# A change to a kernel

A Trainium2 kernel in raw Bass. Each change is traced through the code before it is run; then its result is given, and at the end why.

## The inputs

From the reference program:

~~~python
kernel_name = 'mk_macaron_d2_jaxref_r8_463be0'
~~~

The reference program's inputs, by name, type and shape:

~~~text
L0_attn_x: float32 [1, 1024, 512]
L0_attn_bv_q: float32 [4, 128]
L0_attn_bv_k: float32 [4, 128]
L0_attn_bv_v: float32 [4, 128]
L0_ffn_Wq: float32 [64, 512]
L0_ffn_Wr: float32 [48, 64]
L0_ffn_aux_keys: float32 [128, 64]
L0_ffn_aux_values: float32 [128, 512]
L0_ffn_Wvd: float32 [32, 512]
L0_ffn_Wvu: float32 [512, 32]
L0_ffn_Wu1: float32 [128, 512]
L0_ffn_bu1: float32 [128]
L0_ffn_Wu2: float32 [1, 128]
L0_ffn_bu2: float32 [1]
L0_ffn_gate_w1: float32 []
L0_ffn_gate_bias: float32 []
L0_ffn_log_rel: float32 [128]
L1_attn_wq: float32 [512, 512]
L1_attn_wk: float32 [512, 512]
L1_attn_wv: float32 [512, 512]
L1_attn_wo: float32 [512, 512]
L1_ffn_gate_w: float32 [8, 512]
L1_ffn_w1: float32 [8, 800, 512]
L1_ffn_w2: float32 [8, 512, 800]
L1_ffn_w3: float32 [8, 800, 512]
~~~

## The kernel

This version passes the check below. Parts that the changes do not touch are left out, as marked.

~~~python
from contextlib import ExitStack
import numpy as np
import concourse.bass as bass
from concourse import mybir
ALU = mybir.AluOpType
ACT = mybir.ActivationFunctionType
AX = mybir.AxisListType
F32 = mybir.dt.float32
BF16 = mybir.dt.bfloat16
U32 = mybir.dt.uint32
P = 128
T, D = 1024, 512
NT = T // P
C = D // P
HT_ = T // 2
BOT, RDIM, NSLOT, VB = 64, 48, 128, 32
NH0 = 4
NH1, HD1 = 32, 16
GH = 4
NG = NH1 // GH
SLOTS = 6
KS = SLOTS * HD1
VC = HD1 + 1
HP = HD1 // 2
QRING = 4
NE, FF, TOPK = 8, 800, 2
SR = 32
NSTR = P // SR
NSTEP = -(-((T * TOPK + NE * (SR - 1)) // SR) // NSTR)
NBLK = NSTEP * NSTR
FH = FF // 2
FC = FF // P
FR = FF - FC * P
EPS = 1e-5
NEG = -1.0e30
HOLE = -3.0e38
PSUM_F = 512
def macaron_program(nc, A, out, stages=6):
    ctx = ExitStack()
    with ctx:
        def sb(name, shape, dt=F32):
            return ctx.enter_context(nc.sbuf_tensor(name, shape, dt))
        def sem(name):
            return ctx.enter_context(nc.semaphore(name))
        X = sb("X", [P, NT, D])
        HH = sb("HH", [P, NT * D + C * T])
# ... lines 47 to 49 left out
        identb = sb("identb", [P, P], BF16)
        mask_ts = sb("mask_ts", [P, P], BF16)
        mask_st = sb("mask_st", [P, P], BF16)
# ... lines 53 to 69 left out
        STAT = sb("STAT", [P, NT, 6])
        MV = sb("MV", [P, NT, 2])
        RS = sb("RS", [P, NT])
        VE = sb("VE", [P, NT])
        MH = sb("MH", [P, NT])
# ... lines 75 to 81 left out
        MK = sb("MK", [BOT + 1, 2 * NSLOT])
        U = sb("U", [NSLOT, D])
        QKB = sb("QKB", [P, NH0])
        VBR = sb("VBR", [P, D])
        gateT = sb("gateT", [P, C, SR])
        ARENA_F = 36000
# ... lines 88 to 90 left out
            def take(shape, dt=F32, parts=P):
                n = int(np.prod(shape))
                words = n if dt in (F32, U32) else (n + 1) // 2
                ap = arena[0:parts, at[0]:at[0] + words]
                at[0] += words
                assert at[0] <= ARENA_F, at[0]
                if dt != F32:
                    ap = ap.bitcast(dt)
                if len(shape) > 1:
                    names = "abcdefg"[:len(shape)]
                    ap = ap.rearrange(f"p ({' '.join(names)}) -> p {' '.join(names)}",
                                      **{k: v for k, v in zip(names, shape)})
                return ap
            return take
        PS = ctx.enter_context(nc.psum_tensor("PS", [P, 8, PSUM_F], F32))
        s_xin = [sem(f"s_xin{i}") for i in range(NT)]
        s_x = sem("s_x")
# ... lines 108 to 116 left out
        def S(name):
            if name not in sems:
                sems[name] = sem(name)
            return sems[name]
        counts = {"dve": 0, "act": 0, "pool": 0}
        def chain(eng, key, s):
            def link(ins):
                counts[key] += 1
                ins.then_inc(s, 1)
                eng.wait_ge(s, counts[key])
                return ins
            return link
        def end_stage(eng, k, engines=4):
            eng.drain().then_inc(stage_end, 1)
            eng.wait_ge(stage_end, engines * (k + 1))
        SL = ["ffn0", "attn0", "ffn0", "moe", "attn1", "moe"][:stages]
        SECOND = 8800
# ... lines 134 to 148 left out
        CSR = arena[0:2 * NT, SECOND - P:SECOND]
# ... lines 150 to 152 left out
        HS = [(H1, HT1), (H1, HT1), (H2, HT2), (H2, HT2), (H1, HT1), (H1, HT1)]
        FB = [(0, 1), (2, 3), (0, 1), (2, 3), (2, 3), (2, 3)]
        take = carve()
        gT = take([T])
        MSK = take([NT, NSLOT])
        ATT = take([NT, NSLOT])
        EW = take([NT, NSLOT])
        EWT = take([NT, P])
        M8 = take([NT, 8])
        NMX = take([NT])
        SM = take([NT])
        VH, LV, NORM, SGL, UN, GT, GM, RSM, XA, XO = (take([NT]) for _ in range(10))
        ML = take([1])
        qT = arena[0:BOT + 1, SECOND - P - T:SECOND - P]
        take = carve()
        HST = take([C, T])
# ... lines 169 to 171 left out
        XB = take([2, D])
        XBT = take([2, C, P])
        AC = take([FF])
        ACT_T = take([2, FC, P])
        ACT_R = take([4, SR])
        YB = take([2, D])
# ... lines 178 to 180 left out
        for j in (2, 0, 1):
# ... lines 182 to 184 left out
            if j == 0:
                YT = held[:, 0:TOPK * NT * D].rearrange("p (a b d) -> p a b d", a=NT, b=TOPK)
# ... lines 187 to 189 left out
        GE = xbt[:, 0:NT * TOPK * (NSTEP + 1)].rearrange("p (a b) -> p a b", b=NSTEP + 1)
        at = 2 * D + 2 * C * P
        OHL = arena[:, at:at + NT * TOPK * P // 2].bitcast(BF16).rearrange("p (a b) -> p a b", b=P)
        yb = YB.rearrange("p u d -> p (u d)").bitcast(BF16)
        OHH = yb[:, 0:3 * NT * TOPK * NSTEP].rearrange("p (a n b) -> p a n b", n=3, b=NSTEP)
        RT = sb("RT", [P, 1160])
# ... lines 196 to 211 left out
        WT = rtake([NT, 2])
        FALL = rtake([NT])
        LESS = rtake([NT])
        DEN = rtake([NT])
        OH = rtake([NT, 2, NE])
        MM = rtake([NT + 1, NE], BF16)
        NB32 = rtake([NE, T // SR])
        NBK = rtake([NE])
        BB = rtake([NE])
        BASE = rtake([NE])
        POSE = rtake([NT, NE])
        POSK = rtake([NT, 2, NE])
        POSF = rtake([NT, 2])
        STREAM, ROW, STEP = (rtake([NT * TOPK]) for _ in range(3))
        LOW = rtake([NT * TOPK], BF16)
        CUTS = rtake([NT * TOPK, NSTR - 1])
        FOUND = rtake([3, NSTEP])
        HOLES = rtake([NSTEP])
        FROM = rtake([NSTEP])
        TO = rtake([NSTEP])
        GIDX = rtake([NSTEP], U32)
        SIDX = rtake([NSTEP], U32)
        EBC = rtake([2, NE])
        EBF = rtake([2])
        EBP = rtake([2])
        EBX = rtake([1], U32)
        HD = nc.dram_tensor("h_scratch", [T, D], F32, kind="Internal").ap()
        YS = nc.dram_tensor("y_scratch", [1 + TOPK * T + NBLK * SR, D], F32, kind="Internal").ap()
        take = carve()
        CS = take([2, T])
        RO = take([2, 2, HT_])
        PARTS = take([2, 6, HT_], BF16)
        REC = take([4 * GH])
        MST = take([T], BF16)
        MP = take([2, GH, NT])
        NM = take([NT, GH])
        M3 = take([NT, GH, 3], BF16)
        WQKV = take([3, C, D])
        TR = take([2, HT_])
        QT = take([QRING, GH, T], BF16)
        KT = take([QRING, GH, T], BF16)
        VAW = NH1 * VC + (32 - VC)
        VA = take([NT, VAW])
        WRAW = arena[:, 26464:26464 + 2 * C * D].rearrange("p (n c d) -> p n c d", n=2, c=C)
        PB = WQKV.rearrange("p n c d -> p (n c d)").rearrange("p (a h t) -> p a h t", a=3, h=GH)
        WO = CS.rearrange("p n t -> p (n t)").rearrange("p (c d) -> p c d", c=C)
        OT = HT1[:, 0, :].rearrange("p (a t) -> p a t", a=2)
        MASKW = U[:].bitcast(BF16)
        OTM = H1
        OTT = HT1
        CSD = nc.dram_tensor("cs_scratch", [1, 2 * T], F32, kind="Internal").ap()
        SPD = nc.dram_tensor("split_scratch", [2, 2, 6, P, T], BF16, kind="Internal").ap()
        block = ctx.enter_context(nc.Block())
        def cols(J, i):
            return max(J * HT_, i * P), (J + 1) * HT_
        STEPS0 = [(J, h, i) for J in range(2) for h in range(NH0) for i in range(4 * J + 4)]
        TURN_AT0 = {STEPS0.index((1, 1, 3)): 0, STEPS0.index((1, 1, 5)): 1,
                    STEPS0.index((1, 1, 7)): 2, STEPS0.index((1, 2, 1)): 3}
        PRE_LOADS = [(wrT, "wrT"), (keysT, "keysT"), (valuesT, "valuesT"), (wvdT, "wvdT"), (wr, "wr"), (wvuT, "wvuT")]
        LATE_LOADS = [(wu2T, "ffn_wu2T"), (headsel, "headsel"), (identb, "identb"), (mask_st, "mask_st"),
                      (mask_ts, "mask_ts"), (tri, "tri")]
        def whole(t):
            return t if isinstance(t, bass.AP) else t[:]
# ... lines 275 to 310 left out
        def dve_init(eng, link):
            eng.memset(gateT[:], 0.0).then_inc(S("s_gate0"), 1)
            eng.memset(ones[:], 1.0)
            eng.memset(meanw[:], 1.0 / T).then_inc(S("s_meanw"), 1)
            def x_in(i):
                eng.wait_ge(s_xin[i], 16)
                eng.sem_inc(s_x, 1)
            dve_front(eng, link, 0, x_in)
# ... lines 319 to 347 left out
        def pe_init(eng):
            eng.wait_ge(S("s_ident"), 16)
            for i in range(4):
                pe_front(eng, 0, i)
            eng.wait_ge(S("s_prein"), 16 * len(PRE_LOADS))
            for c in range(C):
                mm = eng.matmul(PS[0:VB, 5, 0:NSLOT], wvdT[:, c, :], valuesT[:, c, :], start=(c == 0), stop=(c == C - 1))
# ... lines 355 to 363 left out
        def pe_binds(eng):
            eng.wait_ge(S("s_pre2c"), 1)
            eng.wait_ge(S("s_binds"), 1)
            eng.wait_ge(S("s_late"), 16 * len(LATE_LOADS))
            for h in range(NH0):
                mm = eng.matmul(PS[:, 6, h * P:(h + 1) * P], headsel[:, h, :], b_hard[:, 2, :], start=True, stop=True)
            eng.transpose(PS[:, 5, 0:NH0], b_qk, ident[0:NH0, 0:NH0])
            eng.wait_ge(S("s_small"), 16)
            eng.transpose(PS[0:2 * NT, 5, P:2 * P], small[:, 16:32], ident[:]).then_inc(S("s_bindp"), 1)
        def act_binds(eng):
            eng.wait_ge(S("s_bindp"), 1)
            eng.copy(VBR[:], PS[:, 6, :])
            eng.copy(QKB[:], PS[:, 5, 0:NH0])
            eng.copy(CSR, PS[0:2 * NT, 5, P:2 * P]).then_inc(S("s_csr"), 1)
        def instance(k):
            return SL[:k].count(SL[k])
        BEHIND = [3, 3, 3, 3, 2, 2]
        def dve_front(eng, link, k, update):
            lag = BEHIND[k]
            for n in range(NT + lag):
                if n < NT:
                    update(n)
                if 0 <= n - 1 < NT:
                    eng.wait_ge(s_x, NT * k + n)
                    eng.bn_stats(STAT[:, n - 1, :], X[:, n - 1, :]).then_inc(s_stat, 1)
                if 0 <= n - lag < NT:
# ... lines 390 to 401 left out
        def pool_front(eng, link, k, n=1):
            for j in range(0, NT, n):
                eng.wait_ge(s_moments, NT * k + j + n)
                link(eng.tensor_scalar(VE[:, j:j + n], MV[:, j:j + n, 1], EPS, None, ALU.add))
                eng.tensor_tensor(RS[:, j:j + n], VE[:, j:j + n], MH[:, j:j + n], ALU.pow).then_inc(s_rstd, n)
        def top_bank(k, i):
            return ((7, 4), (6, 7))[instance(k)][i % 2]
# ... lines 409 to 421 left out
        def dve_top(eng, link, k, i):
            f = instance(k)
            eng.wait_ge(S("s_lgt"), NT * f + i + 1)
            scores = PS[:, top_bank(k, i), 0:NE]
            link(eng.max(V8[:, i, :], scores))
            eng.max_index(I8[:, i, :], V8[:, i, :], scores).then_inc(S("s_top"), 1)
        def pe_front(eng, k, i):
            eng.wait_ge(s_h, NT * k + i + 1)
            if i >= 2:
                eng.wait_ge(s_ht, NT * k + i - 1)
            for c in range(C):
                tr = eng.transpose(PS[:, FB[k][i % 2], c * P:(c + 1) * P], HS[k][0][:, i, c * P:(c + 1) * P], ident[:])
            tr.then_inc(s_tr, 1)
            if SL[k] == "ffn0" and i == 4:
                eng.wait_ge(s_ht, NT * k + 4)
                pe_u(eng, k, 0, range(C))
        def act_front(eng, k, i):
            eng.wait_ge(s_tr, NT * k + i + 1)
            eng.copy(HS[k][1][:, :, i * P:(i + 1) * P],
                     PS[:, FB[k][i % 2], :].rearrange("p (c t) -> p c t", c=C)).then_inc(s_ht, 1)
        def pe_u(eng, k, J, pieces):
            for c in pieces:
                mm = eng.matmul(PS[:, 3 + J, :], wu1T[:, c, :], HS[k][1][:, c, J * HT_:(J + 1) * HT_],
                                start=(c == 0), stop=(c == C - 1))
            if c == C - 1:
                mm.then_inc(S("s_u"), 1)
        def scores_of(i):
            return PS[:, (0, 1, 5, 6)[i // 2], i % 2 * 2 * NSLOT:(i % 2 + 1) * 2 * NSLOT]
        AUX = (0, 1, 5, 6)
        def pe_ffn0(eng, k, f):
# ... lines 452 to 460 left out
            def scores(J):
                eng.wait_ge(S("s_qc"), 2 * f + J + 1)
                for i in range(4 * J, 4 * J + 4):
                    mm = eng.matmul(scores_of(i), qT[:, i * P:(i + 1) * P], MK[:], start=True, stop=True)
                mm.then_inc(S("s_sc"), 1)
# ... lines 466 to 478 left out
            if f == 0:
                eng.wait_ge(S("s_csr"), 1)
                eng.wait_ge(S("s_late"), 16 * len(LATE_LOADS))
            scores(1)
            for i in range(NT):
                eng.wait_ge(S("s_g"), 2 * f + i // 4 + 1)
                mm = eng.matmul(PS[:, 7, i:i + 1], gT[:, i * P:(i + 1) * P], wu2T[:], start=True, stop=True)
            mm.then_inc(S("s_lrn"), 1)
            def turn(i):
                eng.wait_ge(S("s_ew"), NT * f + i + 1)
                tr = eng.transpose(PS[:, 3 + i // 4, (i % 4) * P:(i % 4 + 1) * P], EW[:, i, :], ident[:])
                if i % 4 == 3:
                    tr.then_inc(S("s_ewt"), 1)
            def mix(i):
                eng.wait_ge(S("s_ewc"), 2 * f + i // 4 + 1)
                if i < 4:
                    eng.wait_ge(S("s_nmx"), 2 * f + i // 2 + 1)
                else:
                    eng.wait_ge(s_x, NT * (k + 1) + i - 3)
                eng.matmul(PS[:, AUX[i % 4], :], EWT[:, i, :], U[:], start=True, stop=True).then_inc(S("s_aux"), 1)
            for i in range(4):
# ... lines 500 to 517 left out
        def act_gelu(eng, f, J):
            eng.wait_ge(S("s_small"), 16)
            eng.wait_ge(S("s_u"), 2 * f + J + 1)
            eng.activation(gT[:, J * HT_:(J + 1) * HT_], PS[:, 3 + J, :], ACT.Gelu_apprx_tanh, bias=bu1).then_inc(S("s_g"), 1)
        def act_ffn0(eng, link, k, f):
            eng.wait_ge(S("s_vh"), f + 1)
# ... lines 524 to 531 left out
            def weigh(J):
                eng.wait_ge(S("s_nmx"), 2 * f + J + 1)
                for i in range(4 * J, 4 * J + 4):
                    eng.activation(EW[:, i, :], ATT[:, i, :], ACT.Exp, bias=NMX[:, i:i + 1],
                                   accum_out=SM[:, i:i + 1]).then_inc(S("s_ew"), 1)
            def turned(J):
                eng.wait_ge(S("s_ewt"), 2 * f + J + 1)
                eng.copy(EWT[:, 4 * J:4 * J + 4, :], PS[:, 3 + J, :].rearrange("p (a t) -> p a t", a=4)).then_inc(S("s_ewc"), 1)
# ... lines 540 to 550 left out
        def dve_ffn0(eng, link, k, f):
# ... lines 552 to 558 left out
            for J in range(2):
                eng.tensor_copy(qT[0:BOT, J * HT_:(J + 1) * HT_], PS[BOT * J:BOT * J + BOT, 2, :]).then_inc(S("s_qc"), 1)
            eng.wait_ge(S("s_ml"), f + 1)
            link(eng.tensor_reduce(ML, PS[:, 2, 0:NT], AX.X, ALU.add))
# ... lines 563 to 566 left out
            def choose(J):
                eng.wait_ge(S("s_sc"), 2 * f + J + 1)
                for i in range(4 * J, 4 * J + 4):
                    ins = eng.max(M8[:, i, :], scores_of(i)[:, 0:NSLOT])
                link(ins)
                for i in range(4 * J, 4 * J + 4):
                    ins = eng.match_replace(MSK[:, i, :], M8[:, i, :], scores_of(i)[:, 0:NSLOT], HOLE)
                link(ins)
            def mask(J):
                four = slice(4 * J, 4 * J + 4)
                link(eng.tensor_scalar(MSK[:, four, :], MSK[:, four, :], HOLE / 3, NEG, ALU.is_gt, ALU.mult))
                for i in range(4 * J, 4 * J + 4):
                    ins = eng.tensor_tensor_reduce(ATT[:, i, :], scores_of(i)[:, NSLOT:2 * NSLOT], MSK[:, i, :], 1.0, HOLE,
                                                   ALU.add, ALU.max, NMX[:, i:i + 1])
                link(ins)
                eng.tensor_scalar(NMX[:, four], NMX[:, four], -1.0, None, ALU.mult).then_inc(S("s_nmx"), 1)
            def gate(J):
                four = slice(4 * J, 4 * J + 4)
                eng.wait_ge(S("s_ew"), NT * f + 4 * J + 4)
                link(eng.reciprocal(RSM[:, four], SM[:, four]))
                link(eng.scalar_tensor_tensor(GM[:, four], UN[:, four], 0.5, RSM[:, four], ALU.mult, ALU.mult))
# ... lines 588 to 600 left out
            def add_mix(i):
                if i == 4:
                    gate(1)
                eng.wait_ge(S("s_aux"), NT * f + i + 1)
                eng.wait_ge(S("s_xh"), NT * f + i + 1)
                eng.scalar_tensor_tensor(X[:, i, :], PS[:, AUX[i % 4], :], GM[:, i:i + 1], X[:, i, :],
                                         ALU.mult, ALU.add).then_inc(s_x, 1)
            dve_front(eng, link, k + 1, add_mix)
        LAG0 = 2
# ... lines 610 to 658 left out
        def dve_attn0(eng, link, k):
# ... lines 660 to 666 left out
            def add_head(J, h):
                g = NH0 * J + h
                tiles = slice(4 * J, 4 * J + 4)
                eng.wait_ge(S("s_av0"), sum(4 * a + 4 for a, _ in [(a, b) for a in range(2) for b in range(NH0)][:g + 1]))
                vb = VBR[:, h * P:(h + 1) * P].unsqueeze(1).broadcast_to([P, 4, P])
                eng.tensor_tensor(OV0[:, g % 2, :].rearrange("p (a d) -> p a d", a=4),
                                  PS[:, 6 + g % 2, :].rearrange("p (a d) -> p a d", a=4), vb,
                                  ALU.mult).then_inc(S("s_o0c"), 1)
                eng.wait_ge(S("s_o0c"), g + 1)
                xs = X[:, tiles, h * P:(h + 1) * P]
                return eng.tensor_tensor(xs, xs, OV0[:, g % 2, :].rearrange("p (a d) -> p a d", a=4), ALU.add)
            def moments(J):
                eng.wait_ge(s_x, NT * (k + 1) + 4 * J + 4)
                for j in (2 * J, 2 * J + 1):
                    for i in (2 * j, 2 * j + 1):
                        eng.bn_stats(STAT[:, i, :], X[:, i, :]).then_inc(s_stat, 1)
                    eng.wait_ge(s_stat, NT * (k + 1) + 2 * j + 2)
                    for i in (2 * j, 2 * j + 1):
                        ins = eng.bn_aggr(MV[:, i, :], STAT[:, i, :])
                    ins.then_inc(s_moments, 2)
            def normal(J):
                for i in range(4 * J, 4 * J + 4):
                    if i % 2 == 0:
                        eng.wait_ge(s_rstd, NT * (k + 1) + i + 2)
                    eng.tensor_scalar(h_out[:, i, :], X[:, i, :], MV[:, i, 0:1], RS[:, i:i + 1],
                                      ALU.subtract, ALU.mult).then_inc(s_h, 1)
            for h in range(NH0):
                ins = add_head(0, h)
            ins.then_inc(s_x, 4)
            moments(0)
            add_head(1, 0)
            normal(0)
            for h in range(1, NH0):
                ins = add_head(1, h)
            ins.then_inc(s_x, 4)
            moments(1)
            normal(1)
# ... lines 704 to 708 left out
        LOADS = NSTEP + 1
# ... lines 710 to 714 left out
        def paired(p):
            return p < NSTEP - 2
        def y_done(p):
            return p + 2 if paired(p) and p % 2 == 0 else p + 1
        def last_rows(p, j):
            r = (j + p % 2) % NSTR
            return slice(SR * r, SR * r + SR)
        def up_in(eng, j, a, e, cond=None):
            eng.dma_start(W13[j][:, a].rearrange("p m c f -> p m (c f)"),
                          A["w13"][e, :, :, 2 * a:2 * a + 2].rearrange("e p m c f -> p (e m) (c f)"),
                          cond=cond).then_inc(w13_in[a], 16)
        def down_in(eng, j, e, cond=None):
            at = 0
            for part in W2A[j]:
                n = part.shape[1]
                eng.dma_start(part.rearrange("p c d -> p (c d)"),
                              A["w2a"][e, :, at:at + n].rearrange("e p c d -> p (e c d)"),
                              cond=cond).then_inc(w2_in, 16)
                at += n
        def tail_in(eng, p, j, e):
            eng.dma_start(W2B[p % 2][last_rows(p, j)], A["w2b"][e].rearrange("e p d -> p (e d)")).then_inc(w2b_in[p % 2], 16)
        def guess(j):
            return slice(2 * j, 2 * j + 1)
        def guess_in(eng, f, j):
            for a in range(2):
                up_in(eng, j, a, guess(j))
            down_in(eng, j, guess(j))
        def sp_moe(eng, k, f):
# ... lines 743 to 787 left out
            if f == 0:
                eng.wait_ge(S("s_csd"), 16)
                eng.dma_start(CS.rearrange("p n t -> p (n t)"), CSD.broadcast_to([P, 2 * T])).then_inc(S("s_cs"), 16)
        def rows_back(eng, i, j):
            eng.dma_start(YT[:, i, j, :], YS[1 + j * T + i * P:1 + j * T + (i + 1) * P, :]).then_inc(yl_in[i], 16)
        def pool_moe(eng, link, k, f):
            def gather(p):
                u = p % 2
                if p == 2:
                    eng.wait_ge(S("s_xturn"), f + 1)
                elif p > 2 or f == 1:
                    eng.wait_ge(S("m_xt"), (NSTEP - 1) * f + max(p - 2, 0))
                eng.indirect_dma_start(XB[:, u, :], None, HD[:, :],
                                       bass.IndirectOffsetOnAxis(ap=GIDX[:, p:p + 1], axis=0)).then_inc(xg_in[u], 16)
# ... lines 802 to 806 left out
            def scatter(p):
                eng.wait_ge(S("m_yc"), NSTEP * f + p + 1)
                eng.indirect_dma_start(YS[:, :], bass.IndirectOffsetOnAxis(ap=SIDX[:, p:p + 1], axis=0),
                                       YB[:, p % 2, :], None).then_inc(y_out[p % 2], 16)
# ... lines 811 to 813 left out
                    scatter(p - 5)
                    scatter(p - 4)
            for p in range(NSTEP - 4, NSTEP):
                scatter(p)
            if f == 0:
                pool_front(eng, link, k + 1)
        def pe_moe(eng, k, f):
            eng.wait_ge(S("s_mm"), f + 1)
            ranks = PS[:, 4, 0:(NT + 1) * NE].rearrange("p (a e) -> p a e", e=NE)
            eng.matmul(ranks, trib[:], MM, start=True, stop=False, skip_group_check=True)
            for i in range(NT):
                mm = eng.matmul(ranks[:, i + 1:NT + 1], onesb[:], MM[:, i:i + 1, :].broadcast_to([P, NT - i, NE]),
                                start=False, stop=(i == NT - 1), skip_group_check=True)
            mm.then_inc(S("s_rank"), 1)
            eng.wait_ge(S("s_low"), f + 1)
            first, *others = [m for t in (1, 0) for m in range(t, NT * TOPK, TOPK)]
            for m in (first, *others):
                n = 3 if m % TOPK == 1 else 2
                mm = eng.matmul(PS[:, 5, 0:n * NSTEP], OHL[:, m, :], OHH[:, m, 0:n].rearrange("p n b -> p (n b)"),
                                start=(m == first), stop=(m == others[-1]), skip_group_check=True)
            mm.then_inc(S("s_inv"), 1)
            eng.wait_ge(xg_in[0], 16 * (NSTEP // 2 * f + 1))
            for c in range(C):
                tr = eng.transpose(PS[:, 6, c * P:(c + 1) * P], XB[:, 0, c * P:(c + 1) * P], ident[:])
            tr.then_inc(S("s_xturn"), 1)
            def up(p):
                G, u = NSTEP * f + p, p % 2
                if p == 0:
                    eng.wait_ge(S("m_xfirst"), f + 1)
                else:
                    eng.wait_ge(S("m_xt"), (NSTEP - 1) * f + p)
                if G > 0:
# ... lines 846 to 860 left out
            def down(p):
# ... lines 862 to 877 left out
                for j in range(NSTR):
                    for q in ends:
                        rows = last_rows(q, j)
                        mm = eng.matmul(PS[SR * j:SR * j + SR, 4 + q % 2, :], ACT_R[rows, (NSTEP * f + q) % 4, :],
                                        W2B[q % 2][rows, :], start=False, stop=True, skip_group_check=True)
                mm.then_inc(S("m_y"), len(ends))
            for p in range(NSTEP):
                up(p)
# ... lines 886 to 892 left out
        def act_moe(eng, link, k, f):
            eng.wait_ge(S("s_fall"), f + 1)
            eng.activation(LESS, FALL, ACT.Exp).then_inc(S("s_less"), 1)
            eng.wait_ge(S("s_xturn"), f + 1)
            eng.copy(XBT[:, 0], PS[:, 6, :].rearrange("p (c t) -> p c t", c=C)).then_inc(S("m_xfirst"), 1)
            for p in range(NSTEP + 1):
                G = NSTEP * f + p
# ... lines 900 to 927 left out
        def dve_moe(eng, link, k, f):
            if f == 0:
                eng.wait_ge(S("s_late"), 16 * len(LATE_LOADS))
                eng.memset(MM[:, NT, :], 0.0)
                eng.memset(onesb[:], 1.0)
# ... lines 933 to 979 left out
            link(eng.tensor_tensor(EBP[:, 1:2], EBF[:, 0:1], EBP[:, 0:1], ALU.not_equal))
            eng.scalar_tensor_tensor(EBX, EBP[:, 1:2], float(NE), EBF[:, 0:1], ALU.mult, ALU.add).then_inc(S("s_eb"), 1)
            eng.tensor_tensor(FALL, V8[:, :, 1], V8[:, :, 0], ALU.subtract).then_inc(S("s_fall"), 1)
            eng.wait_ge(S("s_inv"), f + 1)
# ... lines 984 to 995 left out
            def turn_rows(p):
                G, u = NSTEP * f + p, p % 2
                eng.wait_ge(xg_in[u], 16 * (NSTEP // 2 * f + p // 2 + 1))
                if G >= 2:
                    eng.wait_ge(S("m_h"), 2 * G - 2)
                for a in range(NSTR):
                    for b in range(NSTR):
                        src = XB[SR * a:SR * a + SR, u, :].rearrange("p (c f) -> p c f", c=C)
                        tr = eng.transpose(XBT[SR * b:SR * b + SR, u, :, SR * a:SR * a + SR], src[:, :, SR * b:SR * b + SR])
                tr.then_inc(S("m_xt"), 1)
            def product(G, hf):
                eng.wait_ge(S("m_sg"), 2 * G + hf + 1)
                half = AC[:, hf * FH:(hf + 1) * FH]
                eng.tensor_tensor(half, half, PS[:, 2 * hf + 1, 0:FH], ALU.mult).then_inc(S("m_act"), 1)
# ... lines 1010 to 1025 left out
            def add_rows(i):
                eng.wait_ge(yl_in[i], 16 * TOPK * (f + 1))
                link(eng.scalar_tensor_tensor(X[:, i, :], YT[:, i, 0, :], WT[:, i, 0:1], X[:, i, :], ALU.mult, ALU.add))
                eng.scalar_tensor_tensor(X[:, i, :], YT[:, i, 1, :], WT[:, i, 1:2], X[:, i, :],
                                         ALU.mult, ALU.add).then_inc(s_x, 1)
            if f == 0:
                dve_front(eng, link, k + 1, add_rows)
# ... lines 1033 to 1035 left out
        QSLOT = (0, 0, 1, 1, 0, 2)
        KSLOT = (0, 1, 0, 1, 2, 0)
        SCALE1 = HD1 ** -0.5
        WORK = [("qk", 1, 0, 0), ("qk", 0, 0, 0), ("qk", 1, 0, 1), ("qk", 0, 0, 1),
                ("qk", 1, 1, 0), ("qk", 0, 1, 0), ("qk", 1, 1, 1), ("qk", 0, 1, 1),
                ("v", 0), ("v", 1), ("v", 2), ("v", 3), ("v", 4), ("v", 5), ("v", 6), ("v", 7)]
        QK_AT = [w for w, it in enumerate(WORK) if it[0] == "qk"]
        STEPS1 = [(J, i) for J in range(2) for i in range(4 * J + 4)]
        LEAD1 = 1.25
        def plan_attn1():
            def project(w):
                return [("pm", w, j) for j in range(8 if WORK[w][0] == "qk" else 4)]
            def split(r):
                return [("r1", r), ("p3", r), ("sw", r)]
            plan = []
            for w in range(8):
                plan += project(w) + [("rope", w)] + (split(w - 1) if w >= 1 else [])
                if w == 4:
                    plan.append(("ld", 0))
                if w == 6:
                    plan.append(("ld", 1))
            plan += split(7)
            maxima = []
            for g in range(NG):
                at = 0.0
                for h in range(GH):
                    for i in range(NT):
                        at += i + 2
                        maxima.append((g - LEAD1 + at / (44.0 * GH), ("max", g, h, i)))
                maxima.append((g + 1 - LEAD1, ("shift", g)))
                maxima.append((g + 1 - LEAD1 + 0.08, ("mtr", g)))
            others = []
            for g in range(NG):
                at = 0.0
                for n, (J, i) in enumerate(STEPS1):
                    lo, hi = cols(J, i)
                    for h in range(GH):
                        at += 1 + (hi - lo) / P
                        others.append((g + at / (48.0 * GH), ("exp", g, J, i, h)))
                    if n >= 1:
                        others.append((g + at / (48.0 * GH), ("av", g) + STEPS1[n - 1]))
                    if n == 4:
                        others.append((g + at / (48.0 * GH), ("oc", g, 0)))
                others.append((g + 1 + 2e-3, ("av", g, 1, 7)))
                others.append((g + 1 + 2e-3, ("oc", g, 1)))
                others.append((g + 0.5, ("turn", g, 0)))
                others.append((g + 1.06, ("turn", g, 1)))
                if g + QRING < NG:
                    others.append((g + 1 + 2e-3, ("ld", g + QRING)))
            for w in range(8, 16):
                at = (w - 8) * LEAD1 / 8 - LEAD1
                others += [(at + LEAD1 / 8 * j / 4, u) for j, u in enumerate(project(w))]
                others.append((at + LEAD1 / 8 * 0.99, ("vc", w - 8)))
            both = sorted(maxima + others, key=lambda u: u[0])
            return plan + [u for _, u in both]
        PLAN1 = plan_attn1()
        RING1 = [u for u in PLAN1 if u[0] in ("max", "mtr", "turn")]
        RING_AT = {u: m for m, u in enumerate(RING1)}
        RING_BANK, RING_FREE = {}, {}
        def lay_ring():
            held, at = [0] * 4, 0
            for m, u in enumerate(RING1):
                n = 1 if u[0] == "max" and u[3] < 4 else 2
                if n == 2 and at % 2:
                    at += 1
                banks = [(at + j) % 4 for j in range(n)]
                RING_BANK[u], RING_FREE[u] = banks[0], max(held[b] for b in banks)
                for b in banks:
                    held[b] = m + 1
                at += n
        lay_ring()
        def numbered():
            seen = {}
            for unit in PLAN1:
                n = seen.get(unit[0], 0)
                seen[unit[0]] = n + 1
                yield unit, n
        def ring(u):
            return RING_BANK[u]
        def done_before(w, kind):
            return sum(it[0] == kind for it in WORK[:w])
        def qk_of(w):
            return WORK[w][1:]
        def restack(eng, x, g):
            dst, slots = ((QT, QSLOT), (KT, KSLOT))[x]
            rows = SPD[x][g // 4].rearrange("(a r) (f h) t -> a (r f) h t", r=2, f=HP)
            n = 3 if g == 1 else 1
            at = g % QRING
            for s in range(SLOTS):
                eng.dma_start(dst[s * HD1:(s + 1) * HD1, at:at + n].rearrange("p g h t -> p (g h) t"),
                              rows[slots[s], :, at * GH:(at + n) * GH]).then_inc(S(f"s_ld{at}"), 16)
        def restacked(g):
            at = min(g, 1) if g < QRING else g % QRING
            return S(f"s_ld{at}"), 32 * SLOTS * (1 if g < QRING or at >= 2 else 2)
        def sp_attn1_weights(eng):
            eng.wait_ge(S("m_y"), NSTEP)
            for n in (1, 0):
                eng.dma_start(WRAW[:, n], A["wqkv"][:, n]).then_inc(S("s_wraw"), 16)
            eng.dma_start(WQKV[:, 2], A["wqkv"][:, 2]).then_inc(S("s_wv"), 16)
        def act_attn1_weights(eng):
            eng.wait_ge(S("s_wraw"), 32)
            for n in (1, 0):
                for c in range(C):
                    for half in range(2):
                        cols2 = slice(half * 256, (half + 1) * 256)
                        ins = eng.copy(WQKV[:, n, c, cols2].rearrange("p (two f h) -> p two f h", two=2, f=HP),
                                       WRAW[:, n, c, cols2].rearrange("p (h f two) -> p two f h", f=HP, two=2))
            ins.then_inc(S("s_wqk"), 1)
        def sp_attn1(eng, k):
            eng.wait_ge(stage_end, 4 * k)
            eng.wait_ge(S("s_one3"), 1)
            eng.dma_start(KT[KS:KS + 3].rearrange("p r h t -> p (r h) t"),
                          MST[0:3].unsqueeze(1).broadcast_to([3, QRING * GH, T])).then_inc(S("s_kones"), 16)
            for u, n in numbered():
                if u[0] == "sw":
# ... lines 1151 to 1153 left out
                    eng.dma_start(SPD[x][half, :, :, J * HT_:(J + 1) * HT_].rearrange("a p t -> p a t"),
                                  PARTS[:, r % 2]).then_inc(S(f"s_pw{r % 2}"), 16)
                elif u[0] == "ld":
                    g = u[1]
                    half = g // 4
                    for b in range(2):
                        eng.wait_ge(S(f"s_pw{b}"), 32 * (half + 1))
                    if g >= QRING:
                        eng.wait_ge(S("s_av"), 12 * (g - QRING + 1))
                    restack(eng, 1, g)
                    restack(eng, 0, g)
                    if g == QRING:
                        eng.wait_ge(S("s_rope"), len(QK_AT))
                        eng.dma_start(WO, A["wo"]).then_inc(S("s_wo"), 16)
                elif u[0] == "mtr":
                    g = u[1]
                    eng.wait_ge(S("s_md"), RING_AT[u] + 1)
                    if g >= QRING:
                        eng.wait_ge(S("s_av"), 12 * (g - QRING + 1))
                    for h in range(GH):
                        eng.dma_start(QT[KS:KS + 3, g % QRING, h, :], MST[3 * h:3 * h + 3, :]).then_inc(S("s_mr"), 16)
            eng.wait_ge(S("s_av"), 12 * NG)
            for j in range(3):
                guess_in(eng, 1, j)
        def pool_attn1(eng, link, k):
            eng.memset(VA[:, :, 0:NH1 * VC].rearrange("p a (h c) -> p a h c", c=VC)[:, :, :, HD1:VC], 1.0)
            eng.memset(VA[:, :, NH1 * VC:VAW], 1.0).then_inc(S("s_va1"), 1)
            eng.wait_ge(S("s_va1"), 1)
            for r in range(len(QK_AT)):
                eng.wait_ge(S("s_rope"), r + 1)
                eng.tensor_tensor(RO[:, r % 2, 0, :], RO[:, r % 2, 0, :], TR[:, 0, :], ALU.subtract)
                eng.tensor_tensor(RO[:, r % 2, 1, :], RO[:, r % 2, 1, :], TR[:, 1, :], ALU.add).then_inc(S("s_radd"), 1)
            pool_front(eng, link, k + 1)
        def pe_project(eng, k, w, j):
            at = 4 + 2 * (w % 2)
            if j == 0 and w >= 2:
                eng.wait_ge(S("s_rope"), done_before(w - 1, "qk"))
                if done_before(w - 1, "v"):
                    eng.wait_ge(S("s_vc"), done_before(w - 1, "v"))
            if WORK[w][0] == "qk":
                x, half, J = qk_of(w)
                par, c = j // C, j % C
                first = half * 256 + par * P
                mm = eng.matmul(PS[:, at + par, :], WQKV[:, x, c, first:first + P], HS[k][1][:, c, J * HT_:(J + 1) * HT_],
                                start=(c == 0), stop=(c == C - 1))
                last = j == 2 * C - 1
            else:
                i = WORK[w][1]
                mm = eng.matmul(PS[:, at, :], HS[k][1][:, j, i * P:(i + 1) * P], WQKV[:, 2, j, :],
                                start=(j == 0), stop=(j == C - 1))
                last = j == C - 1
            if last:
                mm.then_inc(S("s_proj"), 1)
        EARLY1 = 2
        def pe_front_attn1(eng, k):
            for i in range(4):
                pe_front(eng, k, i)
            eng.wait_ge(S("s_wqk"), 1)
            eng.wait_ge(S("s_wv"), 16)
            eng.wait_ge(s_ht, NT * k + 4)
            eng.wait_ge(S("m_yc"), NSTEP)
            for w in range(EARLY1):
                for j in range(2 * C):
                    pe_project(eng, k, w, j)
                pe_front(eng, k, 4 + 2 * w)
                pe_front(eng, k, 5 + 2 * w)
        def pe_attn1(eng, k):
            eng.wait_ge(s_ht, NT * k + NT)
            for u, n in numbered():
# ... lines 1223 to 1238 left out
                elif kind == "mtr":
                    g = u[1]
                    eng.wait_ge(S("s_m3"), g + 1)
                    for i in range(NT):
                        tr = eng.transpose(PS[0:3 * GH, ring(u), :].bitcast(BF16)[:, i * P:(i + 1) * P],
                                           M3[:, i].rearrange("p h k -> p (h k)"), identb[:])
                    tr.then_inc(S("s_mf"), 1)
                elif kind == "exp":
                    g, J, i, h = u[1:]
                    slot = g % QRING
                    lo, hi = cols(J, i)
                    if n == 0:
                        eng.wait_ge(S("s_kones"), 16)
                        eng.wait_ge(S("s_rope"), len(QK_AT))
                        eng.wait_ge(S("s_vc"), NT)
                    if J == 0 and i == 0 and h == 0:
                        eng.wait_ge(S("s_mr"), 16 * GH * (g + 1))
                    if n >= 3:
                        eng.wait_ge(S("s_p"), n - 2)
                    bank = PS[:, 4 + n % 3, :]
                    diag = i >= 4 * J
                    mm = eng.matmul(bank[:, 0:hi - lo], KT[0:KS + 3, slot, h, i * P:(i + 1) * P],
                                    QT[0:KS + 3, slot, h, lo:hi], start=True, stop=not diag, skip_group_check=True)
                    if diag:
                        mm = eng.matmul(bank[:, 0:P], identb[:], mask_st[:], start=False, stop=True,
                                        skip_group_check=True)
                    mm.then_inc(S("s_st"), 1)
                elif kind == "av":
                    g, J, i = u[1:]
                    lo, hi = cols(J, i)
                    eng.wait_ge(S("s_p"), GH * (n + 1))
                    if i == 0 and 2 * g + J > 0:
                        eng.wait_ge(S("s_oc"), 2 * g + J)
                    for h in range(GH):
                        mm = eng.matmul(PS[32 * h:32 * h + 32, 7, lo - J * HT_:HT_],
                                        VA[:, i, (GH * g + h) * VC:(GH * g + h) * VC + 32],
                                        PB[:, n % 3, h, 0:hi - lo],
                                        start=(i == 0), stop=(i == 4 * J + 3), skip_group_check=True)
                    mm.then_inc(S("s_av"), 1)
                elif kind == "turn":
                    g, J = u[1:]
                    eng.wait_ge(S("s_oc"), 2 * g + J + 1)
                    for j in range(4):
                        tr = eng.transpose(PS[:, ring(u), j * P:(j + 1) * P], OT[:, J, j * P:(j + 1) * P], ident[:])
                    tr.then_inc(S("s_mf"), 1)
            eng.wait_ge(S("s_wo"), 16)
            eng.wait_ge(S("s_md"), len(RING1))
            for i in range(NT + 1):
                if i < NT:
# ... lines 1288 to 1293 left out
                if 0 <= j < NT:
                    eng.wait_ge(S("s_ott"), j + 1)
                    if j >= 2:
                        eng.wait_ge(s_x, NT * (k + 1) + j - 1)
                    for c in range(C):
                        mm = eng.matmul(PS[:, 4 + j % 2, :], OTT[:, c, j * P:(j + 1) * P], WO[:, c, :],
# ... lines 1300 to 1309 left out
        def act_attn1(eng, link, k):
            for u, n in numbered():
# ... lines 1312 to 1320 left out
                elif kind == "r1":
                    r = u[1]
                    eng.wait_ge(S("s_radd"), r + 1)
                    if r >= 2:
                        eng.wait_ge(S(f"s_pw{r % 2}"), 16 * (r // 2))
                    eng.copy(PARTS[:, r % 2, 0:2, :], RO[:, r % 2]).then_inc(S("s_p1"), 1)
                elif kind == "p3":
                    r = u[1]
                    eng.wait_ge(S("s_r1"), r + 1)
                    eng.copy(PARTS[:, r % 2, 2:4, :], RO[:, r % 2]).then_inc(S("s_p2"), 1)
                elif kind == "exp":
                    g, J, i, h = u[1:]
                    lo, hi = cols(J, i)
                    if n == 0:
                        eng.wait_ge(S("s_proj"), len(WORK))
                    eng.wait_ge(S("s_st"), n + 1)
                    if n >= 3 * GH:
                        eng.wait_ge(S("s_av"), n // GH - 2)
                    eng.activation(PB[:, (n // GH) % 3, h, 0:hi - lo], PS[:, 4 + n % 3, 0:hi - lo], ACT.Exp,
                                   scale=SCALE1).then_inc(S("s_p"), 1)
                elif kind == "oc":
                    g, J = u[1:]
                    eng.wait_ge(S("s_av"), 12 * g + (4 if J == 0 else 12))
                    if g >= 1:
                        eng.wait_ge(S("s_mf"), RING_AT[("turn", g - 1, J)] + 1)
                    eng.copy(OT[:, J, :], PS[:, 7, :]).then_inc(S("s_oc"), 1)
            for i in range(NT + 4):
# ... lines 1348 to 1353 left out
        def dve_attn1(eng, link, k):
# ... lines 1355 to 1358 left out
            for u, n in numbered():
                kind = u[0]
                if kind == "rope":
                    r = u[1]
                    w = QK_AT[r]
                    J = qk_of(w)[2]
# ... lines 1365 to 1408 left out
                elif kind == "turn":
# ... lines 1410 to 1413 left out
                    if 2 * g + J > 0:
                        eng.wait_ge(S("s_md"), RING_AT[("turn", g, 0) if J else ("turn", g - 1, 1)] + 1)
                    link(eng.reciprocal(rec, o[:, :, :, HD1]))
                    eng.tensor_tensor(OTM[:, 4 * J:4 * J + 4, g * GH * HD1:(g + 1) * GH * HD1].rearrange(
                        "p a (h d) -> p a h d", h=GH), o[:, :, :, 0:HD1],
                        rec.unsqueeze(3).broadcast_to([P, 4, GH, HD1]), ALU.mult).then_inc(S("s_md"), 1)
            def add_out(i):
                eng.wait_ge(S("s_wop"), i + 1)
                eng.tensor_tensor(X[:, i, :], X[:, i, :], PS[:, 4 + i % 2, :], ALU.add).then_inc(s_x, 1)
            dve_front(eng, link, k + 1, add_out)
        @block.sync
        def _(sp):
            sp_init(sp)
            for k, kind in enumerate(SL):
                if kind == "moe":
                    sp_moe(sp, k, instance(k))
                if kind == "attn1":
                    sp_attn1(sp, k)
            for i in range(NT):
                sp.wait_ge(s_x, NT * len(SL) + i + 1)
                sp.dma_start(out[i * P:(i + 1) * P, :], X[:, i, :]).then_inc(S("s_out"), 16)
            sp.wait_ge(S("s_out"), 16 * NT)
        @block.gpsimd
        def _(pool):
            link = chain(pool, "pool", c_pool)
            pool_init(pool, link)
            for k, kind in enumerate(SL):
                if kind in ("ffn0", "attn0"):
                    pool_front(pool, link, k + 1, 1 if kind == "ffn0" else 2)
                elif kind == "moe":
                    pool_moe(pool, link, k, instance(k))
                else:
                    pool_attn1(pool, link, k)
                end_stage(pool, k)
# ... lines 1448 to 1494 left out
    def rows(w):
        return c(w.reshape(-1, P, w.shape[-1]).transpose(1, 0, 2))
# ... lines 1497 to 1529 left out
def build_program(nc, arrays, stages=6):
    aps = {n: nc.dram_tensor(f"in_{n}", a.shape, mybir.dt.from_np(a.dtype), kind="ExternalInput").ap()
           for n, a in arrays.items()}
    out = nc.dram_tensor("out_x", (T, D), F32, kind="ExternalOutput").ap()
    macaron_program(nc, aps, out, stages)
def kernel(**inputs):
    import concourse.bacc as bacc
    from concourse.bass_utils import run_bass_kernel_spmd
    nc = bacc.Bacc("TRN2", target_bir_lowering=False, num_devices=1)
    arrays = laid_out({n: np.asarray(a) for n, a in inputs.items()})
    build_program(nc, arrays)
    r = run_bass_kernel_spmd(nc, [{f"in_{n}": a for n, a in arrays.items()}], core_ids=[0])
    return np.asarray(r.results[0]["out_x"]).reshape(1, T, D)
~~~

## The check

Each version is built for the chip and then run in the instruction-level simulator with its race detector on. The run must end, and the outputs must be finite and agree with the reference within bounds. A version can fail by a data race, a semaphore race, a deadlock, NaN or inf, wrong values, a read of memory that it has not written, or a refusal by the build. The simulator fills memory that was never written with NaN and refuses most reads of bytes that still belong to an earlier tile. The race detector takes semaphore waits and drains, with what follows from them, as order. Queue order serves between TensorE's matmuls and transposes, except in the row-tile case below; on another engine it does not order a compute instruction's write after an earlier compute instruction's read, whatever the distance. It also counts as data races, when nothing orders them, two engines on one PSUM bank and 32-partition quadrant, reads included; two matmuls from different row tiles of one tiling mode into one bank and quadrant; and two Pool instructions in which different Q7 cores both read or both write the same 16 partitions, the cores being counted from each operand's start partition. A wait on an engine's compute instruction covers its earlier compute instructions. Most reads of SBUF or PSUM bytes last written under another tensor's name are refused, padding included.

## Change 1, to the kernel above

~~~diff
--- before.py
+++ after.py
@@ -253,7 +253,9 @@
         VAW = NH1 * VC + (32 - VC)
         VA = take([NT, VAW])
         WRAW = arena[:, 26464:26464 + 2 * C * D].rearrange("p (n c d) -> p n c d", n=2, c=C)
-        PB = WQKV.rearrange("p n c d -> p (n c d)").rearrange("p (a h t) -> p a h t", a=3, h=GH)
+        pb_at = WQKV.rearrange("p n c d -> p (n c d)").rearrange("p (a h t) -> p a h t", a=3, h=GH)
+        PB = [pb_at[:, 0], pb_at[:, 1], pb_at[:, 2], RO.rearrange("p a b t -> p (a b) t"),
+              PARTS.rearrange("p a b t -> p (a b t)")[:, 0:2 * GH * HT_].bitcast(F32).rearrange("p (h t) -> p h t", h=GH)]
         WO = CS.rearrange("p n t -> p (n t)").rearrange("p (c d) -> p c d", c=C)
         OT = HT1[:, 0, :].rearrange("p (a t) -> p a t", a=2)
         MASKW = U[:].bitcast(BF16)
@@ -1064,6 +1066,10 @@
                         maxima.append((g - LEAD1 + at / (44.0 * GH), ("max", g, h, i)))
                 maxima.append((g + 1 - LEAD1, ("shift", g)))
                 maxima.append((g + 1 - LEAD1 + 0.08, ("mtr", g)))
+            def end_of(g, now):
+                units = [(now, ("av", g) + STEPS1[-2]), (now, ("av", g) + STEPS1[-1]), (now, ("oc", g, 1)),
+                         (now + 0.09, ("turn", g, 1))]
+                return units + ([(now, ("ld", g + QRING))] if g + QRING < NG else [])
             others = []
             for g in range(NG):
                 at = 0.0
@@ -1072,16 +1078,16 @@
                     for h in range(GH):
                         at += 1 + (hi - lo) / P
                         others.append((g + at / (48.0 * GH), ("exp", g, J, i, h)))
-                    if n >= 1:
-                        others.append((g + at / (48.0 * GH), ("av", g) + STEPS1[n - 1]))
-                    if n == 4:
-                        others.append((g + at / (48.0 * GH), ("oc", g, 0)))
-                others.append((g + 1 + 2e-3, ("av", g, 1, 7)))
-                others.append((g + 1 + 2e-3, ("oc", g, 1)))
-                others.append((g + 0.5, ("turn", g, 0)))
-                others.append((g + 1.06, ("turn", g, 1)))
-                if g + QRING < NG:
-                    others.append((g + 1 + 2e-3, ("ld", g + QRING)))
+                    if n % 2 == 1:
+                        now = g + at / (48.0 * GH)
+                        if n >= 3:
+                            others += [(now, ("av", g) + STEPS1[n - 3]), (now, ("av", g) + STEPS1[n - 2])]
+                        elif g >= 1:
+                            others += end_of(g - 1, now)
+                        if n == 5:
+                            others.append((now, ("oc", g, 0)))
+                            others.append((now + 0.09, ("turn", g, 0)))
+            others += end_of(NG - 1, float(NG))
             for w in range(8, 16):
                 at = (w - 8) * LEAD1 / 8 - LEAD1
                 others += [(at + LEAD1 / 8 * j / 4, u) for j, u in enumerate(project(w))]
@@ -1112,6 +1118,8 @@
                 yield unit, n
         def ring(u):
             return RING_BANK[u]
+        def masked_before(n):
+            return sum(i >= 4 * J for J, i in (STEPS1[m % len(STEPS1)] for m in range(n)))
         def done_before(w, kind):
             return sum(it[0] == kind for it in WORK[:w])
         def qk_of(w):
@@ -1183,6 +1191,13 @@
                 eng.wait_ge(S("s_rope"), r + 1)
                 eng.tensor_tensor(RO[:, r % 2, 0, :], RO[:, r % 2, 0, :], TR[:, 0, :], ALU.subtract)
                 eng.tensor_tensor(RO[:, r % 2, 1, :], RO[:, r % 2, 1, :], TR[:, 1, :], ALU.add).then_inc(S("s_radd"), 1)
+            for n in range(NG * len(STEPS1)):
+                J, i = STEPS1[n % len(STEPS1)]
+                if i >= 4 * J:
+                    eng.wait_ge(S("s_p"), GH * (n + 1))
+                    block_ = PB[n % 5][:, :, 0:P]
+                    eng.affine_select(block_, block_, [[0, GH], [1, P]], ALU.is_ge, 0.0, base=0,
+                                      channel_multiplier=-1).then_inc(S("s_pm"), 1)
             pool_front(eng, link, k + 1)
         def pe_project(eng, k, w, j):
             at = 4 + 2 * (w % 2)
@@ -1255,24 +1270,21 @@
                         eng.wait_ge(S("s_mr"), 16 * GH * (g + 1))
                     if n >= 3:
                         eng.wait_ge(S("s_p"), n - 2)
-                    bank = PS[:, 4 + n % 3, :]
-                    diag = i >= 4 * J
-                    mm = eng.matmul(bank[:, 0:hi - lo], KT[0:KS + 3, slot, h, i * P:(i + 1) * P],
-                                    QT[0:KS + 3, slot, h, lo:hi], start=True, stop=not diag, skip_group_check=True)
-                    if diag:
-                        mm = eng.matmul(bank[:, 0:P], identb[:], mask_st[:], start=False, stop=True,
-                                        skip_group_check=True)
-                    mm.then_inc(S("s_st"), 1)
+                    eng.matmul(PS[:, 4 + n % 3, 0:hi - lo], KT[0:KS + 3, slot, h, i * P:(i + 1) * P],
+                               QT[0:KS + 3, slot, h, lo:hi], start=True, stop=True).then_inc(S("s_st"), 1)
                 elif kind == "av":
                     g, J, i = u[1:]
                     lo, hi = cols(J, i)
-                    eng.wait_ge(S("s_p"), GH * (n + 1))
+                    if i >= 4 * J:
+                        eng.wait_ge(S("s_pm"), masked_before(n) + 1)
+                    else:
+                        eng.wait_ge(S("s_p"), GH * (n + 1))
                     if i == 0 and 2 * g + J > 0:
                         eng.wait_ge(S("s_oc"), 2 * g + J)
                     for h in range(GH):
                         mm = eng.matmul(PS[32 * h:32 * h + 32, 7, lo - J * HT_:HT_],
                                         VA[:, i, (GH * g + h) * VC:(GH * g + h) * VC + 32],
-                                        PB[:, n % 3, h, 0:hi - lo],
+                                        PB[n % 5][:, h, 0:hi - lo],
                                         start=(i == 0), stop=(i == 4 * J + 3), skip_group_check=True)
                     mm.then_inc(S("s_av"), 1)
                 elif kind == "turn":
@@ -1333,10 +1345,12 @@
                     lo, hi = cols(J, i)
                     if n == 0:
                         eng.wait_ge(S("s_proj"), len(WORK))
+                        for b in range(2):
+                            eng.wait_ge(S(f"s_pw{b}"), 16 * len(QK_AT) // 2)
                     eng.wait_ge(S("s_st"), n + 1)
-                    if n >= 3 * GH:
-                        eng.wait_ge(S("s_av"), n // GH - 2)
-                    eng.activation(PB[:, (n // GH) % 3, h, 0:hi - lo], PS[:, 4 + n % 3, 0:hi - lo], ACT.Exp,
+                    if n >= 5 * GH:
+                        eng.wait_ge(S("s_av"), n // GH - 4)
+                    eng.activation(PB[(n // GH) % 5][:, h, 0:hi - lo], PS[:, 4 + n % 3, 0:hi - lo], ACT.Exp,
                                    scale=SCALE1).then_inc(S("s_p"), 1)
                 elif kind == "oc":
                     g, J = u[1:]
~~~

### Trace

1. Hunks in order.
   - `PB` becomes a list of five `[P, 4, 512]` float32 views: three over `WQKV`, one over `RO`, one over `PARTS`.
   - `end_of` is added. It holds `av` of steps 10 and 11, `oc(g, 1)`, `turn(g, 1)` and the `ld`.
   - The `av` units now come in pairs after odd steps, and the places of `oc`, `turn` and `ld` move.
   - `masked_before` counts diagonal steps.
   - Pool gains a loop of `affine_select` on `PB[n % 5]`, with the new semaphore `s_pm`.
   - PE drops the `mask_st` matmul from `exp`. `av` waits on `s_pm` for diagonal steps and reads `PB[n % 5]`.
   - ACT waits on `s_pw0` and `s_pw1` at n == 0, its reuse wait becomes `n // GH - 4`, and it writes `PB[.. % 5]`.

2. Do the views fit? `WQKV` is 3*4*512 = 6144 words, which is three slots of 2048. `RO = take([2, 2, HT_])` is 2048 words, viewed as 4 by 512. `PARTS` holds 2*6*512 = 6144 bf16; the slice of 4096 is 2048 words, split by h=4 into 512 each. All lie in the arena, so there is no new name and no growth.

3. Who last touches `WQKV` before slots 0 to 2? ACT at n == 0 waits `S("s_proj"), len(WORK)` = 16, so every projection matmul has finished. This closes.

4. Who last touches `RO` and `PARTS` before slots 3 and 4?
   - `WORK` has 8 qk items, so 8 `sw` DMAs go out, four per parity. The new wait is 16 * 8 // 2 = 64 on each of `s_pw0` and `s_pw1`, their full total, so two transfers in flight cannot meet it early.
   - ACT read `RO` in `p3`, and queue order would not order its later write after that read. The path is `s_p2`, the vector engine's last part, the DMA, then `s_pw`. The SP waits before the DMA are left out (lines 1151 to 1153), as is the vector code. The passing kernel must have the third part complete before this DMA, and that part is derived from `RO` after `s_p2`.
   - Pool's writes to `RO` come before `s_radd`, on which `r1` waits. No printed line leaves a gap.

5. Slot reuse by ACT. Step m uses slot m % 5, whose last user is step m-5. `if n >= 5 * GH: wait_ge(S("s_av"), n // GH - 4)`: at m = 5 the value is 1 (av 0 done), at m = 50 it is 46, at m = 95 it is 91. The `av` matmul of a diagonal step itself followed `s_pm`, so Pool's read and write are covered too.

6. Pool loop. Step n waits `s_p >= 4 * (n + 1)`, which is all four heads. `STEPS1` has 12 steps: J=0 with i 0..3 all diagonal, J=1 with i 4..7 diagonal, so 8 per group and 64 in total. `masked_before(0) + 1` = 1, `masked_before(3) + 1` = 4. For n = 8 (J=1, i=4) it is 4+1 = 5, for n = 12 it is 9, for n = 95 it is 64. Each matches the increment of that step. Only Pool increments `s_pm`.

7. Is the select right? Rows are keys s and columns queries t. For a diagonal step `lo` = i*P, so columns 0 to 127 are the diagonal block. The value is `-p + t`, kept where >= 0, that is t >= s; the head dimension has step 0. The rest gets 0.0. The operands are SBUF float32, so GpSimd never touches PSUM, and every instruction covers all 128 partitions with each core on its own 16 (the Trainium skill, GPSIMD Engine Reference).

8. Is the unmasked exponent dangerous? The row maximum carried in `QT` still stems from the masked maximum, so a future score may exceed it. Overflow needs a scaled excess above about 88. The inputs to the projections are normalised, so this would take extreme weights. The select replaces the value and does not multiply it, so even a large one would vanish. A small risk remains.

9. Do non-diagonal `av` reads have their data? For n = 4..7, `s_p >= 4 * (n + 1)` covers ACT. For diagonal steps, columns beyond P also come from ACT, and Pool's wait on `s_p` precedes `s_pm`, so they follow.

10. Order of `av` units, which `numbered()` relies on. Within g: at n=1 steps 10 and 11 of g-1; at n=3 steps 0,1; n=5 steps 2,3; n=7 steps 4,5; n=9 steps 6,7; n=11 steps 8,9. For g=0, n=1 gives none. At the end, `end_of(7, 8.0)` ties with the last key (192/192 = 1, so 8.0), and the stable sort keeps it after `av` 8,9. The counter equals 12g + step throughout.

11. Could PE and ACT deadlock over slots? On PE, exp of m (n even, m = n) follows `av` up to m-3. For odd m it follows `av` up to m-4. ACT's exp of m needs only `av` m-5. The `av` pair after odd n needs the mask of steps n-3 and n-2, already exponentiated. PE's bank wait `s_p >= n - 2` concerns the exponent three matmuls back. No cycle.

12. Bank 7. `oc(g, 0)` comes at n=5 after `av` steps 2,3 and waits `12 * g + 4`. `av` of step 4 is at n=7 and waits `s_oc >= 2g + 1`. `oc(g-1, 1)` comes at n=1 of g, and `av` step 0 of g, at n=3, waits `s_oc >= 2g`. PE never blocks on an `oc` that ACT reaches later. The `OT` reuse waits for `turn(g-1, J)`: `turn(g-1, 0)` is at g-0.41 against `oc(g, 0)` at g+0.5; `turn(g-1, 1)` is at g+0.2775 against `oc(g, 1)` at g+1.1875.

13. Ring and DMA order. SP, PE, ACT and the vector engine draw on one `PLAN1`, and `lay_ring` is recomputed, so banks and `RING_FREE` follow the new turn places. `ld(g+4)` moves to g+1.1875, while the first `max` of g+4 starts after g+2.75 and `mtr(g+4)` is at g+3.83. On SP, `mtr(g+1)` at g+0.83 is still before that `ld`. The wait `s_av >= 12 * (g + 1)` is met by the `av` pair just before it. The vector lines of `max` and part of `turn` are left out; the printed `s_md` wait names an earlier ring unit.

14. PE's `exp` without the second matmul: `start=True, stop=True` into banks 4 to 6, with one `s_st` per unit as before. Reuse is ordered by `s_p >= n - 2`. `mask_st` stays loaded, so `s_late` counts are unchanged.

15. End of stage. SP loads guesses after `s_av >= 96`, which implies all exponents and all 64 selects. Pool then enters `pool_front`, whose `s_moments` come only after the attention output, so the Pool loop cannot hold up what it depends on. PE's tail on banks 4 and 5 follows `s_md` for all units, whose final turn follows ACT's last `oc` and hence its last exponent.

16. Weighing. No fault was found on the printed lines. The riskiest new access is ACT's first write into `RO` and `PARTS`, closed by the `s_pw` waits at 64 together with the unseen third-part wait. Next are the unmasked exponent and the unseen argument checks of `affine_select`. The forecast is a pass.

Verdict before the run: it passes the check (chance of passing: 84 in 100).

### Result

The version produced NaN or inf.

~~~text
NonfiniteError: dt.float32@PS_set+2048:[[4096, 128], [1, 512]]_acted has 55 nonfinite elements, 0.08392333984375%
~~~

## Trying a fix

Step 8 named unmasked overflow but dismissed it. Offset 2048 in `PS` is bank 4, where n % 3 == 0; `[1, 512]` is a full-width `exp` unit. The likely reading of `_acted` is the output of ACT's `Exp`, with 55 of 65536 values nonfinite. The change removed the `mask_st` matmul, so future keys reach `Exp`, while the maximum carried in `QT` likely covers causal keys only, as step 8 assumed. An early query has few such keys, so 0.25 times an excess above about 355 overflows. `affine_select` comes after `s_p`, too late. A repair must bound diagonal scores before `Exp`. An unmasked maximum could underflow the kept terms, and restoring the matmul would undo the move to Pool. A vector clamp at 200 bounds the exponent at 50.

~~~diff
--- before.py
+++ after.py
@@ -1349,4 +1349,6 @@
                             eng.wait_ge(S(f"s_pw{b}"), 16 * len(QK_AT) // 2)
                     eng.wait_ge(S("s_st"), n + 1)
+                    if i >= 4 * J:
+                        eng.wait_ge(S("s_clamp"), GH * masked_before(n // GH) + h + 1)
                     if n >= 5 * GH:
                         eng.wait_ge(S("s_av"), n // GH - 4)
@@ -1432,4 +1434,10 @@
                         "p a (h d) -> p a h d", h=GH), o[:, :, :, 0:HD1],
                         rec.unsqueeze(3).broadcast_to([P, 4, GH, HD1]), ALU.mult).then_inc(S("s_md"), 1)
+                elif kind == "exp":
+                    g, J, i, h = u[1:]
+                    if i >= 4 * J:
+                        eng.wait_ge(S("s_st"), n + 1)
+                        diag_block = PS[:, 4 + n % 3, 0:P]
+                        eng.tensor_scalar(diag_block, diag_block, 200.0, None, ALU.min).then_inc(S("s_clamp"), 1)
             def add_out(i):
                 eng.wait_ge(S("s_wop"), i + 1)
~~~

Every diagonal block is bounded before `Exp`, and Pool still zeroes its future keys. `s_st` orders the clamp after PE, `s_clamp` puts ACT after it, and `s_p` guards bank reuse. The waits run from 1 to 256, one per diagonal unit, and point to the vector engine's part of the same unit of `PLAN1`. One added semaphore, left-out vector waits and accesses to `RO` or `PARTS` that the overflow hid remain as risks; a pass is likelier than not. Chance of passing: 82 in 100.

The patched version passed the check.

The run confirms that bounding diagonal scores before `Exp` ends the overflow; the patched version was not run on a chip. The patch cures the fault and keeps Pool's select and the five slots. In exchange, ACT now waits for a vector clamp on each of 256 diagonal units. That the maximum in `QT` covers causal keys only was a guess at left-out lines. The run does not test the limit 200 apart from the waits.

## Why change 1 failed

The deciding rule shows in the message: the check also refuses a nonfinite activation output on the way, not only in the final result. Before the change, the `mask_st` matmul, whose values are not printed, evidently lowered future scores before `s_st`, so `Exp` took them to about zero. On a chip the inf would likely do no harm: it lies in entries that the select fills with 0.0, and `s_pm` holds back `av`. That was not run. By that reading, as long as no kept score exceeds 200, the clamp keeps the output of `Exp` finite but changes no value that `av` reads.

The trace in hindsight. Step 8 raised the real cause and rated it only "A small risk", on a wrong ground: "The select replaces the value and does not multiply it, so even a large one would vanish." It assumed that only the final value counts. It also assumed that overflow "would take extreme weights", with no bound behind it. The printed code offers none: query 0 may see only key 0, so its maximum is likely a single score, while up to 127 future keys of the block enter `Exp`, and no printed line normalises the `QT` and `KT` rows after projection. Order was the clue: `eng.wait_ge(S("s_p"), GH * (n + 1))` puts the select after the exponential. Step 7 checked the select's geometry and operands, not what `Exp` produces before it.

Step 4 leaned on what the passing kernel "must have" for `RO`, an inference and not a reading of the omitted lines. The patched version keeps those slots and passed, so the check found no fault there. The recounted slot, mask and plan numbers of steps 5, 6, 10 and 12 hold.

To carry over. When a mask moves from before an exponential to after it, check whether the subtracted maximum bounds the masked entries too. If not, the exponential itself can give inf, and where it does this check fails the version even though a later select would discard the value.
